# A change to a kernel

A Trainium2 kernel in raw Bass for eight cores. Each change is traced through the code before it is run; then its result is given, and at the end why.

## The inputs

From the reference program:

~~~python
kernel_name = 'mk_seq_postln_d1_jaxref_1024_330853'
def setup_inputs(seed: int = 0):
    np.random.seed(seed)
    _w = jnp.asarray
    def _L0_attn_setup():
        import jax, jax.numpy as jnp
        import numpy as np
        B, N, D_MODEL, H = (4, 2048, 1024, 16)
        key = jax.random.key(seed)
        k1, k2, k3 = jax.random.split(key, 3)
        x = jax.random.normal(k1, (B, N, D_MODEL), dtype=jnp.float32)
        Wqkv = jax.random.normal(k2, (3 * D_MODEL, D_MODEL), dtype=jnp.float32) * 0.02
        bqkv = jnp.zeros((3 * D_MODEL,), dtype=jnp.float32)
        Wo = jax.random.normal(k3, (D_MODEL, D_MODEL), dtype=jnp.float32) * 0.02
        bo = jnp.zeros((D_MODEL,), dtype=jnp.float32)
        return {'x': x, 'Wqkv': Wqkv, 'bqkv': bqkv, 'Wo': Wo, 'bo': bo}
    _L0_attn_in = _L0_attn_setup()
    def _L0_ffn_setup():
        import jax, jax.numpy as jnp
        import numpy as np
        H = 1024
        DFF = 4096
        E_ROUTED = 7
        TOP_K = 2
        def _swiglu(flat, gate_w, up_w, down_w):
            g = flat @ gate_w.T
            up = flat @ up_w.T
            return jax.nn.silu(g) * up @ down_w.T
        key = jax.random.key(seed)
        ks = jax.random.split(key, 8)
        s = 0.02
        return {'x': jax.random.normal(ks[0], (4, 2048, H), jnp.float32), 'shared_up': jax.random.normal(ks[1], (DFF, H), jnp.float32) * s, 'shared_gate': jax.random.normal(ks[2], (DFF, H), jnp.float32) * s, 'shared_down': jax.random.normal(ks[3], (H, DFF), jnp.float32) * s, 'routed_up': jax.random.normal(ks[4], (E_ROUTED, DFF, H), jnp.float32) * s, 'routed_gate': jax.random.normal(ks[5], (E_ROUTED, DFF, H), jnp.float32) * s, 'routed_down': jax.random.normal(ks[6], (E_ROUTED, H, DFF), jnp.float32) * s, 'router_w': jax.random.normal(ks[7], (E_ROUTED, H), jnp.float32) * 0.02}
    _L0_ffn_in = _L0_ffn_setup()
    _d = {
        "L0_attn_x": _L0_attn_in["x"],
        "L0_attn_Wqkv": _L0_attn_in["Wqkv"],
        "L0_attn_bqkv": _L0_attn_in["bqkv"],
        "L0_attn_Wo": _L0_attn_in["Wo"],
        "L0_attn_bo": _L0_attn_in["bo"],
        "L0_ffn_shared_up": _L0_ffn_in["shared_up"],
        "L0_ffn_shared_gate": _L0_ffn_in["shared_gate"],
        "L0_ffn_shared_down": _L0_ffn_in["shared_down"],
        "L0_ffn_routed_up": _L0_ffn_in["routed_up"],
        "L0_ffn_routed_gate": _L0_ffn_in["routed_gate"],
        "L0_ffn_routed_down": _L0_ffn_in["routed_down"],
        "L0_ffn_router_w": _L0_ffn_in["router_w"],
    }
    _x0 = _d["L0_attn_x"]
    _d["L0_attn_x"] = jax.random.normal(jax.random.fold_in(jax.random.key(seed), 1), (4, 4096, 1024), dtype=_x0.dtype)
    del _x0
    return _d
~~~

## The kernel

This version passes the check below. Parts that the changes do not touch are left out, as marked.

~~~python
import numpy as np
import concourse.bass as bass
import concourse.mybir as mybir
from concourse.bass_utils import run_bass_kernel_spmd
F32 = mybir.dt.float32
BF16 = mybir.dt.bfloat16
I32 = mybir.dt.int32
AF = mybir.ActivationFunctionType
ALU = mybir.AluOpType
AX = mybir.AxisListType
B, N, D = 4, 4096, 1024
DFF, NEXP = 4096, 7
TOK = 2048
KC = 8
PAIRS = 8
KT = 32
# ... lines 17 to 22 stand in the diff
CHF = 256
ROW = 3 * KC * CHF
RING = 8
X1N = 12
BLK = 2 * TILES
ITER = PAIRS * QCN * KT
ESN = 4
CONVN = 3
CONV_A = 14
MAIN = [(kind, c) for c in range(8) for kind in (("V", "K", "Q") if c < 4 else ("V", "K"))]
KQ = [m for m in MAIN if m[0] != "V"]
GROUPS = []
for m in MAIN:
    GROUPS.append(m)
    if m in KQ[2:]:
        GROUPS.append(("B", KQ.index(m) - 2))
# ... lines 39 to 45 left out
def build_nc():
    nc = bass.Bass("TRN2", target_bir_lowering=False)
    xt_in = nc.dram_tensor("xt_in", [128, 8, KC, 512], F32, kind="ExternalInput").ap()
    xq = nc.dram_tensor("xq", [TOK, D], F32, kind="ExternalInput").ap()
    wqkv_t = nc.dram_tensor("wqkv_t", [128, PAIRS, 3, KC, 128], F32, kind="ExternalInput").ap()
    wo_t = nc.dram_tensor("wo_t", [128, KC * D], F32, kind="ExternalInput").ap()
    bq_c = nc.dram_tensor("bq_c", [128, 8], F32, kind="ExternalInput").ap()
    bk_c = nc.dram_tensor("bk_c", [128, 8], F32, kind="ExternalInput").ap()
    bo_row = nc.dram_tensor("bo_row", [1, D], F32, kind="ExternalInput").ap()
    bv_row = nc.dram_tensor("bv_row", [1, D], F32, kind="ExternalInput").ap()
    ident32 = nc.dram_tensor("ident32", [128, 128], F32, kind="ExternalInput").ap()
    upper = nc.dram_tensor("upper", [128, 128], F32, kind="ExternalInput").ap()
    grid = nc.dram_tensor("grid", [128, 80], F32, kind="ExternalInput").ap()
    sgt = nc.dram_tensor("sgt", [128, KC, DFF], F32, kind="ExternalInput").ap()
    sut = nc.dram_tensor("sut", [128, KC, DFF], F32, kind="ExternalInput").ap()
    sdt = nc.dram_tensor("sdt", [128, 32, D], F32, kind="ExternalInput").ap()
    wtab = nc.dram_tensor("wtab", [NEXP * NCH * 128, ROW], F32, kind="ExternalInput").ap()
    rw_t = nc.dram_tensor("rw_t", [128, KC, 7], F32, kind="ExternalInput").ap()
    out = nc.dram_tensor("out", [TOK, D], F32, kind="ExternalOutput").ap()
# ... lines 65 to 70 stand in the diff
    bq_s = al("bq_s", [128, 8], F32)
    bk_s = al("bk_s", [128, 8], F32)
    ones_m = al("ones_m", [128, 128], BF16)
    ones_f = al("ones_f", [128, 16], F32)
    upp_s = al("upp_s", [128, 128], BF16)
    grid_s = al("grid_s", [128, 80], F32)
# ... lines 77 to 80 left out
    bob_s = al("bob_s", [128, D], F32)
    bst = al("bst", [128, 2, 12], F32)
    mv = al("mv", [128, NT, 2], F32)
    lnv = al("lnv", [128, NT], F32)
    rstd = al("rstd", [128, NT], F32)
    vecs = al("vecs", [128, 12, NT], F32)
    tok_i = al("tok_i", [128, NT], I32)
    zero_i = al("zero_i", [128, BLK], I32)
    slot_i = al("slot_i", [128, 2, NT], I32)
# ... lines 90 to 93 left out
    widx = al("widx", [128, TILES * NCH], I32)
    esm = al("esm", [128, 4, 8], F32)
    nc.sbuf_base = (nc.sbuf_base + 63) // 64 * 64
    r0 = nc.sbuf_base
    attnT = al("attnT", [128, PAIRS, TOK], BF16)
    xT = al("xT", [128, 8, KC, 512], BF16)
    r0_end = nc.sbuf_base
    nc.sbuf_base = r0
    xg = al("xg", [128, 2, D], BF16)
# ... lines 103 to 105 left out
    y0 = nc.sbuf_base
    ystage = al("ystage", [128, 2, 2, D], F32)
    nc.sbuf_base = y0
    hbuf = al("hbuf", [128, 2, 4, 512], BF16)
    s1b = al("s1b", [128, 4, 512], BF16)
    nc.sbuf_base = r0
# ... lines 112 to 120 left out
    etile = al("etile", [128, TILES, 8], F32)
    eft = al("eft", [128, TILES], F32)
    mbf = al("mbf", [128, NT * 8], BF16)
    assert nc.sbuf_base <= y0
    nc.sbuf_base = r0 + 32768
    acc = al("acc", [128, NT, D], F32)
    assert nc.sbuf_base == r0_end
    a0 = r0_end
    nc.sbuf_base = a0
    wo_s = al("wo_s", [128, KC, D], BF16)
    b0 = nc.sbuf_base
    wg, wu, wd = [], [], []
    for i in range(2):
        wg.append(al(f"wg{i}", [128, KC, 512], BF16))
        wu.append(al(f"wu{i}", [128, KC, 512], BF16))
        wd.append(al(f"wd{i}", [128, 4, D], BF16))
    x1T_base = nc.sbuf_base
    nc.sbuf_base = b0 + 24576
    x1b = al("x1b", [128, X1N, D], BF16)
    assert nc.sbuf_base == x1T_base
    x1T = al("x1T", [128, KC, TOK], BF16)
    a_end = nc.sbuf_base
    assert a_end - a0 == RING * 2 * ROW and a_end <= nc.sbuf_top, (a_end, nc.sbuf_top)
# ... lines 144 to 151 stand in the diff
    q_p = al("q_p", [128, 2, TOK], BF16)
    wqkv_s = al("wqkv_s", [128, 2, 3, KC, 128], BF16)
    es = al("es", [128, ESN, 1024], BF16)
    sq = al("sq", [128, 4, QW], BF16)
    avs = al("avs", [128, 2, QW], F32)
    rcp = al("rcp", [128, QW], F32)
    bvb_s = al("bvb_s", [128, D], BF16)
    assert nc.sbuf_base <= a_end
    pz = nc.psum_base
    pb = [nc.alloc_psum_tensor(f"pb{i}", [128, 512], F32) for i in range(8)]
    nc.psum_base = pz
    pbh = [nc.alloc_psum_tensor(f"pbh{i}", [128, 1024], BF16) for i in range(8)]
# ... lines 164 to 168 left out
    sem = nc.alloc_semaphore
    x_in = [sem(f"x_in{i}") for i in range(8)]
    const_in, constb_in, const_set = sem("const_in"), sem("constb_in"), sem("const_set")
    bvb_in, bob_in = sem("bvb_in"), sem("bob_in")
    wqkv_in = [sem("wqkv_in0"), sem("wqkv_in1")]
    proj_done, proj_copied, sq_set, mx_set = sem("proj_done"), sem("proj_copied"), sem("sq_set"), sem("mx_set")
    mx_step, ln_step, nm_set = sem("mx_step"), sem("ln_step"), sem("nm_set")
    s_done, exp_done, av_done = sem("s_done"), sem("exp_done"), sem("av_done")
    avs_set, rcp_set, attn_set = sem("avs_set"), sem("rcp_set"), sem("attn_set")
    x1d_out = [sem("x1d_out0"), sem("x1d_out1")]
    conv_out = [sem(f"conv_out{i}") for i in range(CONVN)]
    res_in, res_set = sem("res_in"), sem("res_set")
    y_done, z_set, st_set, rstd_set, x1_set = (
        sem("y_done"), sem("z_set"), sem("st_set"), sem("rstd_set"), sem("x1_set"))
    bn_set, ln_set = sem("bn_set"), sem("ln_set")
    x1b_set, xt_done, x1T_set, lg_done = (
        sem("x1b_set"), sem("xt_done"), sem("x1T_set"), sem("lg_done"))
    rt_step, prb_set, rank_done, sort_step = sem("rt_step"), sem("prb_set"), sem("rank_done"), sem("sort_step")
    zero_set, list_out, list_in = sem("zero_set"), sem("list_out"), sem("list_in")
    wg_in, wu_in, wd_in = ([sem(f"{n}{i}") for i in range(2)] for n in ("wg_in", "wu_in", "wd_in"))
    g_done, u_done, silu_set, h_set = sem("g_done"), sem("u_done"), sem("silu_set"), sem("h_set")
    o_done, o_added = sem("o_done"), sem("o_added")
    ring_in = [sem(f"ring_in{i}") for i in range(RING)]
# ... lines 192 to 209 stand in the diff
            n = hp * NG + j
            bank = pb[6 + n % 2]
            if part == 0:
                if n >= 2:
                    t.wait_ge(proj_copied, n - 1)
                if kind == "B":
# ... lines 216 to 218 left out
            if kind == "B":
                mm = t.matmul(bank[:], ones_m[:], sq[:, c % 4, :], start=True, stop=True)
            elif kind == "V":
                for kc in range(KC):
                    mm = t.matmul(bank[:, part * 128:(part + 1) * 128], xT[:, c, kc, part * 128:(part + 1) * 128],
                                  wqkv_s[:, hp % 2, 2, kc, :], start=(kc == 0), stop=(kc == KC - 1))
            else:
                for kc in (2 * part, 2 * part + 1):
                    mm = t.matmul(bank[:], wqkv_s[:, hp % 2, 1 if kind == "K" else 0, kc, :], xT[:, c, kc, :],
                                  start=(kc == 0), stop=(kc == KC - 1))
            if kind == "B" or part == 3:
                mm.then_inc(proj_done, 1)
# ... lines 231 to 234 left out
        for it in range(ITER + 2):
            hp, qc, kt = it // (QCN * KT), it // KT % QCN, it % KT
            if it < ITER:
# ... lines 238 to 241 left out
                for h2 in range(2):
                    hs = slice(h2 * 64, h2 * 64 + 64)
# ... lines 244 to 246 left out
            if it >= 2:
# ... lines 248 to 254 left out
                t.matmul(pb[5][:], V_p[:, pa, ka, 64:192], es[:, ia % ESN, 512:1024],
# ... lines 256 to 264 left out
        for i in range(NT + 3):
            if i < NT:
                if i >= 2:
                    t.wait_ge(z_set, 2 * (i - 1))
                for half in range(2):
                    for kc in range(KC):
                        mm = t.matmul(pb[2 * (i % 2) + half][:], attnT[:, kc, i * 128:(i + 1) * 128],
                                      wo_s[:, kc, half * 512:(half + 1) * 512],
                                      start=(kc == 0), stop=(kc == KC - 1))
                    mm.then_inc(y_done, 1)
            if 2 <= i < NT + 2:
                j = i - 2
                t.wait_ge(x1b_set, j + 1)
                if j >= 2:
                    t.wait_ge(x1T_set, j - 1)
                for kc in range(KC):
                    mm = t.transpose(pbh[4 + j % 2][:, kc * 128:(kc + 1) * 128],
                                     x1b[:, j % X1N, kc * 128:(kc + 1) * 128], idbf[:])
                mm.then_inc(xt_done, 1)
            if i >= 3:
                j = i - 3
                t.wait_ge(x1T_set, j + 1)
                for kc in range(KC):
# ... lines 288 to 327 stand in the diff
                t.matmul(pb[7][:, 128:128 + NT * 8], ones_m[:], mbf[:], start=False, stop=True,
# ... lines 329 to 335 stand in the diff
            t.wait_ge(h_set, s - 1)
            for sub in range(2):
                for kc in range(KC):
                    mm = t.transpose(pbh[2 * sub + s % 2][:, kc * 128:(kc + 1) * 128],
                                     xg[:, sub, kc * 128:(kc + 1) * 128], idbf[:])
                mm.then_inc(g_done if sub == 0 else u_done, 1)
        def routed_down(k):
            tl, c = k // NCH, k % NCH
# ... lines 344 to 350 stand in the diff
            for fb in range(2):
                for sub in range(2):
                    for half in range(2):
                        mm = t.matmul(pb[4 + 2 * sub + half][:], hr[:, k % 2, fb, sub * 128:(sub + 1) * 128],
                                      ring[k % RING][:, 2 * KC * CHF + fb * D + half * 512:2 * KC * CHF + fb * D + half * 512 + 512],
                                      start=(c == 0 and fb == 0), stop=(c == NCH - 1 and fb == 1))
                        if c == NCH - 1 and fb == 1 and half == 1:
                            mm.then_inc(yt_done if sub == 0 else ck_done, 1)
            if c < NCH - 1:
                mm.then_inc(ck_done, 1)
        gathered_transpose(0)
        for k in range(NCK):
            tl, c = k // NCH, k % NCH
            if c == NCH - 1 and tl < TILES - 1:
                gathered_transpose(tl + 1)
            s = chunk_step(k)
            t.wait_ge(ring_in[k % RING], 16 * (k // RING + 1))
            t.wait_ge(h_set, s - 1)
            if c == 0:
                t.wait_ge(h_set, gather_step(tl) + 1)
            for part in range(2):
                for fb in range(2):
                    for kc in range(KC):
                        w0 = (part * KC + kc) * CHF + fb * 128
                        mm = t.matmul(pb[2 * part + s % 2][:, fb * 256:(fb + 1) * 256],
                                      ring[k % RING][:, w0:w0 + 128], xgT[:, tl % 2, kc, :],
                                      start=(kc == 0), stop=(kc == KC - 1))
                mm.then_inc(g_done if part == 0 else u_done, 1)
# ... lines 379 to 384 stand in the diff
        v.memset(ones_f[:], 1.0)
        v.memset(zero_i[:], 0).then_inc(zero_set, 1)
        v.memset(V_p[:, :, :, 64:128], 1.0).then_inc(const_set, 1)
        v.wait_ge(const_set, 1)
        v.wait_ge(const_in, 16 * 3)
        v.wait_ge(bvb_in, 16)
        v.tensor_copy(out=tok_i[:], in_=grid_s[:, g_tok:g_tok + NT]).then_inc(zero_set, 1)
        def evict_projection(hp, j):
            kind, c = GROUPS[j]
            n = hp * NG + j
            bank = pb[6 + n % 2]
# ... lines 396 to 399 left out
            if kind == "V":
                v.tensor_tensor(out=V_p[:, hp % 2, 4 * c:4 * c + 4, :].rearrange("p a (b d) -> p a b d", b=3)[:, :, 0:3:2, :],
# ... lines 402 to 404 left out
                                op=ALU.add).then_inc(proj_copied, 1)
            elif kind == "B":
# ... lines 407 to 411 left out
            else:
                b = KQ.index((kind, c))
                dst = (K_p if kind == "K" else q_p)[:, hp % 2, c * 512:(c + 1) * 512]
                bias = (bk_s if kind == "K" else bq_s)[:, hp:hp + 1]
                v.tensor_scalar(out=dst, in0=bank[:], scalar1=bias, scalar2=None, op0=ALU.add).then_inc(proj_copied, 1)
# ... lines 417 to 420 left out
                v.tensor_tensor(out=sq[:, b % 4, :], in0=dst, in1=dst, op=ALU.mult).then_inc(sq_set, 1)
        def bound(hp):
# ... lines 423 to 426 left out
            v.tensor_tensor(out=mh_s[:, 14:15], in0=mh_s[:, 12:13], in1=mh_s[:, 13:14],
                            op=ALU.mult).then_inc(mx_step, 1)
# ... lines 429 to 431 left out
            v.tensor_scalar(out=nm_s[:, hp % 2:hp % 2 + 1], in0=mh_s[:, 15:16], scalar1=-0.125, scalar2=None,
                            op0=ALU.mult).then_inc(nm_set, 1)
        def evict_attention(n):
# ... lines 435 to 438 left out
            v.tensor_copy(out=avs[:, 0, :], in_=pb[4][:]).then_inc(avs_set, 1)
            v.tensor_copy(out=avs[:, 1, :], in_=pb[5][:]).then_inc(avs_set, 1)
        def scale_attention(n, p):
# ... lines 442 to 446 left out
            if p == 7:
                v.wait_ge(rcp_set, 8 * n + 8)
                v.tensor_tensor(out=attnT[0:64, hp, qs], in0=avs[0:64, 0, :], in1=rcp[0:64, :],
                                op=ALU.mult).then_inc(attn_set, 1)
                v.tensor_tensor(out=attnT[64:128, hp, qs], in0=avs[64:128, 1, :], in1=rcp[64:128, :],
                                op=ALU.mult).then_inc(attn_set, 1)
# ... lines 453 to 469 left out
        def normalise(i):
            v.wait_ge(rstd_set, i + 1)
            v.tensor_scalar(out=acc[:, i, :], in0=acc[:, i, :], scalar1=mv[:, i, 0:1], scalar2=rstd[:, i:i + 1],
                            op0=ALU.subtract, op1=ALU.mult).then_inc(x1_set, 1)
        def evict_x1T(j):
            v.wait_ge(xt_done, j + 1)
            v.tensor_copy(out=x1T[:, :, j * 128:(j + 1) * 128],
                          in_=pbh[4 + j % 2][:].rearrange("p (a b) -> p a b", a=KC)).then_inc(x1T_set, 1)
        for i in range(NT + 3):
            if i < NT:
                v.wait_ge(res_set, i + 1)
                for half in range(2):
                    v.wait_ge(y_done, 2 * i + half + 1)
                    v.tensor_tensor(out=acc[:, i, half * 512:(half + 1) * 512],
                                    in0=acc[:, i, half * 512:(half + 1) * 512],
                                    in1=pb[2 * (i % 2) + half][:], op=ALU.add).then_inc(z_set, 1)
                v.wait_ge(z_set, 2 * i + 2)
# ... lines 487 to 489 left out
                v.bn_stats(out=bst[:, i % 2, 6:12], in_=acc[:, i, 512:1024]).then_inc(bn_set, 1)
                v.wait_ge(bn_set, i + 1)
                v.bn_aggr(out=mv[:, i, :], in_=bst[:, i % 2, :]).then_inc(st_set, 1)
# ... lines 493 to 515 left out
        v.tensor_tensor(out=P, in0=P, in1=vecb(2), op=ALU.mult).then_inc(rt_step, 1)
# ... lines 517 to 521 left out
        v.scalar_tensor_tensor(out=T1, in0=T1, scalar=-64.0, in1=iota64, op0=ALU.mult, op1=ALU.add).then_inc(sort_step, 1)
# ... lines 523 to 527 left out
        v.scalar_tensor_tensor(out=T2, in0=O1, scalar=-2.0, in1=P, op0=ALU.mult, op1=ALU.add).then_inc(rt_step, 1)
# ... lines 529 to 533 left out
        v.scalar_tensor_tensor(out=T1, in0=T1, scalar=-64.0, in1=iota64, op0=ALU.mult, op1=ALU.add).then_inc(sort_step, 1)
# ... lines 535 to 541 left out
        v.tensor_tensor(out=mbf[:].rearrange("p (a b) -> p a b", b=8)[:, :, 0:7], in0=O1, in1=O2,
                        op=ALU.add).then_inc(rt_step, 1)
        v.scalar_tensor_tensor(out=vec(7), in0=vec(3), scalar=1e-9, in1=vec(5), op0=ALU.add,
                               op1=ALU.add).then_inc(sort_step, 1)
# ... lines 546 to 548 left out
        v.tensor_tensor(out=vec(9), in0=vec(3), in1=vec(8), op=ALU.mult).then_inc(sort_step, 1)
        v.tensor_tensor(out=vec(10), in0=vec(5), in1=vec(8), op=ALU.mult).then_inc(sort_step, 1)
        def place_slots():
# ... lines 552 to 554 left out
            v.tensor_copy(out=G, in_=pb[7][:, 128:256].rearrange("p (a b) -> p a b", b=8)[:, :, 0:7]).then_inc(rt_step, 1)
# ... lines 556 to 568 left out
            v.tensor_tensor(out=R, in0=R, in1=I, op=ALU.add).then_inc(sort_step, 1)
            v.wait_ge(rt_step, 16)
            v.tensor_tensor_scan(out=esm[:, 1, 0:7], data0=ones_f[:, 0:7], data1=esm[:, 0, 0:7], initial=0.0,
                                 op0=ALU.mult, op1=ALU.add).then_inc(rt_step, 1)
# ... lines 573 to 575 left out
            v.tensor_tensor(out=etile[:, :, 0:6],
                            in0=grid_s[:, g_tile:g_tile + TILES].unsqueeze(2).broadcast_to([128, TILES, 6]),
                            in1=esm[:, 1, 0:6].unsqueeze(1).broadcast_to([128, TILES, 6]),
                            op=ALU.is_ge).then_inc(sort_step, 1)
            v.wait_ge(rt_step, 18)
            v.tensor_scalar(out=esm[:, 3, 0:7], in0=esm[:, 2, 0:7], scalar1=256.0, scalar2=None,
                            op0=ALU.mult).then_inc(rt_step, 1)
# ... lines 583 to 585 left out
            v.tensor_tensor(out=R, in0=R, in1=esm[:, 3, 0:7].unsqueeze(1).broadcast_to([128, NT, 7]),
                            op=ALU.add).then_inc(rt_step, 1)
            v.wait_ge(sort_step, 15)
            v.scalar_tensor_tensor(out=widx[:].rearrange("p (a b) -> p a b", b=NCH),
                                   in0=eft[:].unsqueeze(2).broadcast_to([128, TILES, NCH]), scalar=float(NCH * 128),
                                   in1=grid_s[:, g_row:g_row + NCH].unsqueeze(1).broadcast_to([128, TILES, NCH]),
                                   op0=ALU.mult, op1=ALU.add).then_inc(sort_step, 1)
            v.wait_ge(rt_step, 20)
            v.tensor_tensor(out=T1, in0=O1, in1=R, op=ALU.mult)
            v.tensor_tensor(out=T2, in0=O2, in1=R, op=ALU.mult).then_inc(rt_step, 1)
# ... lines 596 to 599 left out
            v.tensor_copy(out=slot_i[:], in_=vecs[:, 0:2, :]).then_inc(rt_step, 1)
            v.wait_ge(rt_step, 23)
            v.tensor_scalar(out=lo_i[:], in0=slot_i[:], scalar1=127, scalar2=None, op0=ALU.bitwise_and)
            v.tensor_scalar(out=hi_i[:], in0=slot_i[:], scalar1=7, scalar2=None,
                            op0=ALU.logical_shift_right).then_inc(rt_step, 1)
            v.wait_ge(rt_step, 24)
            v.scalar_tensor_tensor(out=adr_i[:], in0=lo_i[:], scalar=float(BLK), in1=hi_i[:], op0=ALU.mult,
                                   op1=ALU.add).then_inc(rt_step, 1)
        def shared_add(u):
            tc = u % TCN
# ... lines 610 to 635 stand in the diff
            if tl >= 2:
                v.wait_ge(u_done, chunk_step((tl - 1) * NCH - 1) + 1)
            v.tensor_copy(out=xgT[:, tl % 2, :, 0:128], in_=pbh[s % 2][:].rearrange("p (a b) -> p a b", a=KC))
            v.wait_ge(u_done, s + 1)
            v.tensor_copy(out=xgT[:, tl % 2, :, 128:256],
                          in_=pbh[2 + s % 2][:].rearrange("p (a b) -> p a b", a=KC)).then_inc(h_set, 1)
        def evict_tile(tl):
            v.wait_ge(yt_done, tl + 1)
# ... lines 644 to 650 stand in the diff
        evict_gathered(0)
        for k in range(NCK):
            tl, c = k // NCH, k % NCH
            if c == NCH - 1 and tl < TILES - 1:
# ... lines 655 to 661 stand in the diff
                            in0=s1r[:, k % 2].rearrange("p a b -> p (a b)"), in1=pb[2 + s % 2][:],
                            op=ALU.mult).then_inc(h_set, 1)
# ... lines 664 to 691 stand in the diff
            s.wait_ge(mx_step, 2 * hp + 2)
            s.activation(out=mh_s[:, 15:16], in_=mh_s[:, 14:15], func=AF.Ln).then_inc(ln_step, 1)
            s.wait_ge(ln_step, 2 * hp + 1)
            s.activation(out=mh_s[:, 15:16], in_=mh_s[:, 15:16], func=AF.Exp, scale=0.5).then_inc(ln_step, 1)
        bound_root(0)
# ... lines 697 to 707 left out
        for i in range(NT + 1):
            if i < NT:
                s.wait_ge(st_set, i + 1)
                s.activation(out=lnv[:, i:i + 1], in_=mv[:, i, 1:2], func=AF.Ln, bias=eps_s[:]).then_inc(ln_set, 1)
                s.wait_ge(ln_set, i + 1)
                s.activation(out=rstd[:, i:i + 1], in_=lnv[:, i:i + 1], func=AF.Exp, scale=-0.5).then_inc(rstd_set, 1)
            if i >= 1:
                j = i - 1
                s.wait_ge(x1_set, j + 1)
                if j >= X1N:
                    s.wait_ge(x1d_out[0], 16 * (NT - X1N))
                    s.wait_ge(xt_done, j - X1N + 1)
# ... lines 720 to 736 stand in the diff
        for k in range(NCK):
            tl, c = k // NCH, k % NCH
            st = chunk_step(k)
            s.wait_ge(g_done, st + 1)
            if k >= 2:
                s.wait_ge(h_set, chunk_step(k - 2) + 1)
            s.activation(out=s1r[:, k % 2].rearrange("p a b -> p (a b)"), in_=pb[st % 2][:],
                         func=AF.Silu).then_inc(silu_set, 1)
# ... lines 745 to 755 stand in the diff
            for b in range(b0, b1):
                if b >= CONVN:
                    g.wait_ge(conv_out[b % CONVN], 16 * (b // CONVN))
                g.dma_start(out=wbf[b * 128:(b + 1) * 128, :].rearrange("p (a b) -> p a b", b=2048),
                            in_=wtab[b * 128:(b + 1) * 128, :].rearrange("p (a b) -> p a b", b=2048)
                            ).then_inc(conv_out[b % CONVN], 16)
        g.dma_start(out=wqkv_s[:, 0], in_=wqkv_t[:, 0, :, :, :]).then_inc(wqkv_in[0], 16)
        for c in range(8):
            g.dma_start(out=xT[:, c], in_=xt_in[:, c]).then_inc(x_in[c], 16)
            if c == 0:
                g.dma_start(out=bvb_s[:], in_=bass.AP(bv_row.tensor, 0, [[0, 128], [1, D]])).then_inc(bvb_in, 16)
# ... lines 767 to 771 left out
        for hp in range(2, PAIRS):
            g.wait_ge(proj_done, NG * (hp - 1))
            g.dma_start(out=wqkv_s[:, hp % 2], in_=wqkv_t[:, hp, :, :, :]).then_inc(wqkv_in[hp % 2], 16)
            convert((hp - 2) * CONV_A, (hp - 1) * CONV_A)
        g.wait_ge(proj_done, NG * PAIRS)
        for i in range(NT):
            g.dma_start(out=acc[:, i, :], in_=xq[i * 128:(i + 1) * 128, :]).then_inc(res_in, 16)
        g.wait_ge(bob_in, 16)
        for i in range(NT):
# ... lines 781 to 787 stand in the diff
                g.wait_ge(g_done, (fq - 1) * TCN * 4)
            if fq == 1:
                g.wait_ge(xt_done, NT)
                g.wait_ge(x1d_out[0], 16 * (NT - X1N))
                g.wait_ge(x1d_out[1], 16 * X1N)
            g.dma_start(out=wg[par][:], in_=sgt[:, :, fs]).then_inc(wg_in[par], 16)
            if fq >= 2:
                g.wait_ge(u_done, (fq - 1) * TCN * 4)
            g.dma_start(out=wu[par][:], in_=sut[:, :, fs]).then_inc(wu_in[par], 16)
# ... lines 797 to 803 stand in the diff
                g.wait_ge(list_out, 16)
                g.wait_ge(rt_step, 25)
                for k in range(2):
                    for i in range(NT):
                        g.indirect_dma_start(out=slot_d, out_offset=bass.IndirectOffsetOnAxis(adr_i[:, k, i:i + 1], 0),
                                             in_=tok_i[:, i:i + 1], in_offset=None).then_inc(list_out, 16)
# ... lines 810 to 812 left out
        def gather_tokens(tl):
            if tl == 0:
                g.wait_ge(sort_step, 16)
            else:
                g.wait_ge(u_done, gather_step(tl - 1) + 1)
            for sub in range(2):
                g.indirect_dma_start(out=xg[:, sub, :], out_offset=None, in_=x1d,
                                     in_offset=bass.IndirectOffsetOnAxis(list_s[:, 2 * tl + sub:2 * tl + sub + 1], 0),
                                     ).then_inc(xg_in, 16)
        gather_tokens(0)
        for i in range(CONVN):
            g.wait_ge(conv_out[i], 16 * len(range(i, n_conv, CONVN)))
# ... lines 825 to 847 stand in the diff
        y.dma_start(out=grid_s[:], in_=grid).then_inc(const_in, 16)
        y.dma_start(out=bob_s[:], in_=bass.AP(bo_row.tensor, 0, [[0, 128], [1, D]])).then_inc(bob_in, 16)
        for i in range(NT):
# ... lines 851 to 866 stand in the diff
        block.scalar(scalar_program)
        block.gpsimd(gpsimd_program)
        block.sync(sync_program)
    return nc
def _pack_inputs(L0_attn_x, L0_attn_Wqkv, L0_attn_bqkv, L0_attn_Wo, L0_attn_bo,
# ... lines 872 to 893 left out
    bo_row = np.ascontiguousarray(bo.reshape(1, D))
    bv_row = np.ascontiguousarray(bv.reshape(1, D))
    wo_t = np.ascontiguousarray(Wo.T.reshape(KC, 128, D).transpose(1, 0, 2).reshape(128, KC * D))
    def by_k(w):
        return np.ascontiguousarray(np.asarray(w, f32).T.reshape(KC, 128, DFF).transpose(1, 0, 2))
    sgt, sut = by_k(L0_ffn_shared_gate), by_k(L0_ffn_shared_up)
    sdt = np.ascontiguousarray(np.asarray(L0_ffn_shared_down, f32).T.reshape(32, 128, D).transpose(1, 0, 2))
    wtab = np.empty((NEXP, NCH, 128, ROW), f32)
    half = KC * CHF
# ... lines 903 to 918 left out
    shared = dict(wqkv_t=wqkv_t, wo_t=wo_t, bq_c=bq_c, bk_c=bk_c, bo_row=bo_row,
                  bv_row=bv_row, ident32=np.eye(128, dtype=f32),
                  upper=np.triu(np.ones((128, 128), f32), 1), grid=grid,
                  sgt=sgt, sut=sut, sdt=sdt, wtab=wtab, rw_t=rw_t)
# ... lines 923 to 928 left out
        in_maps.append(dict(shared, xt_in=np.ascontiguousarray(xt), xq=np.ascontiguousarray(own)))
# ... lines 930 to 938 left out
~~~

## The check

Each version is built for the chip and then run in the instruction-level simulator with its race detector on. The run must end, and the outputs must be finite and agree with the reference within bounds. A version can fail by a data race, a semaphore race, a deadlock, NaN or inf, wrong values, a read of memory that it has not written, or a refusal by the build. The simulator fills memory that was never written with NaN and refuses most reads of bytes that still belong to an earlier tile.

## Change 1, to the kernel above

~~~diff
--- before.py
+++ after.py
@@ -17,6 +17,7 @@
 QCN, QW = 4, 512
 NT = 16
 FQN = 8
+FA = 6
 TCN = 4
 TILES = (2 * TOK + NEXP * 255) // 256
 NCH = 16
@@ -65,6 +66,7 @@
     wbf = nc.dram_tensor("wbf", [NEXP * NCH * 128, ROW], BF16, kind="Internal").ap()
     x1d = nc.dram_tensor("x1d", [TOK, D], BF16, kind="Internal").ap()
     slot_d = nc.dram_tensor("slot_d", [128 * BLK, 1], I32, kind="Internal").ap()
+    x1td = nc.dram_tensor("x1td", [128, KC, TOK], BF16, kind="Internal").ap()
     ybuf = nc.dram_tensor("ybuf", [TILES * 256, D], F32, kind="Internal").ap()
     al = nc.alloc_sbuf_tensor
     idbf = al("idbf", [128, 128], BF16)
@@ -144,8 +146,21 @@
     nc.sbuf_base = a0
     ring = [al(f"ring{i}", [128, ROW], BF16) for i in range(RING)]
     nc.sbuf_base = a0
-    yg = al("yg", [128, 3, 2, D], F32)
-    outb = al("outb", [128, 3, D], F32)
+    wg2, wu2, wd2 = [], [], []
+    for i in range(2):
+        nc.sbuf_base = a0 + 61440 * i
+        wg2.append(al(f"wg2{i}", [128, KC, 512], BF16))
+        wu2.append(al(f"wu2{i}", [128, KC, 512], BF16))
+        wd2.append(al(f"wd2{i}", [128, 4, D], BF16))
+    outb = al("outb", [128, 2, D], F32)
+    s1e = al("s1e", [128, 4, 512], BF16)
+    assert nc.sbuf_base <= a_end
+    nc.sbuf_base = a0 + 24576
+    x1T2 = al("x1T2", [128, TCN, KC, 512], BF16)
+    assert nc.sbuf_base <= a0 + 61440
+    nc.sbuf_base = r0
+    yg = al("yg", [128, 2, 2, D], F32)
+    assert nc.sbuf_base <= y0
     nc.sbuf_base = b0
     K_p = al("K_p", [128, 2, N], BF16)
     V_p = al("V_p", [128, 2, KT, 192], BF16)
@@ -192,18 +207,26 @@
     xg_in, ck_done = sem("xg_in"), sem("ck_done")
     yt_done, yv_set, ya_set = sem("yt_done"), sem("yv_set"), sem("ya_set")
     y_out = [sem("y_out0"), sem("y_out1")]
-    yg_in = [sem(f"yg_in{i}") for i in range(3)]
+    yg_in = [sem(f"yg_in{i}") for i in range(2)]
+    x1td_out = sem("x1td_out")
+    x1T2_in = [sem(f"x1T2_in{i}") for i in range(TCN)]
+    wg2_in, wu2_in, wd2_in = ([sem(f"{n}{i}") for i in range(2)] for n in ("wg2_in", "wu2_in", "wd2_in"))
     f_set, fst_set, fbn_set, fln_set, frs_set, fo_set = (
         sem("f_set"), sem("fst_set"), sem("fbn_set"), sem("fln_set"), sem("frs_set"), sem("fo_set"))
-    store_out = [sem(f"store_out{i}") for i in range(3)]
+    store_out = [sem(f"store_out{i}") for i in range(2)]
     SH_UNITS = FQN * TCN
-    SH_STEPS = SH_UNITS * 4
+    UA = FA * TCN
+    SA = UA * 4
     NCK = TILES * NCH
+    def shared_step(i):
+        return i if i < SA else i + 17 * TILES
+    def shared_silu(i):
+        return i + 1 if i < SA else i + 1 + NCK
     def chunk_step(k):
         t, c = k // NCH, k % NCH
-        return SH_STEPS + 1 + 17 * t + c + (1 if c == NCH - 1 and t < TILES - 1 else 0)
+        return SA + 1 + 17 * t + c + (1 if c == NCH - 1 and t < TILES - 1 else 0)
     def gather_step(t):
-        return SH_STEPS if t == 0 else SH_STEPS + 17 * t - 1
+        return SA if t == 0 else SA + 17 * t - 1
     def tensor_program(t):
         def project(hp, j, part):
             kind, c = GROUPS[j]
@@ -288,40 +311,59 @@
                     mm = t.matmul(pb[6][:, j * 8:j * 8 + 7], x1T[:, kc, j * 128:(j + 1) * 128], rw_s[:, kc, 0:7],
                                   start=(kc == 0), stop=(kc == KC - 1))
                 mm.then_inc(lg_done, 1)
+        def shared_up(u):
+            fq, tc = u // TCN, u % TCN
+            par = fq % 2
+            w_g, w_u = (wg[par], wu[par]) if fq < FA else (wg2[fq - FA], wu2[fq - FA])
+            if tc == 0:
+                if fq < FA:
+                    t.wait_ge(wg_in[par], 16 * (fq // 2 + 1))
+                    t.wait_ge(wu_in[par], 16 * (fq // 2 + 1))
+                else:
+                    t.wait_ge(wg2_in[fq - FA], 16)
+                    t.wait_ge(wu2_in[fq - FA], 16)
+            if u == 0:
+                t.wait_ge(z_set, 2 * NT)
+            if UA <= u < UA + TCN:
+                t.wait_ge(x1T2_in[tc], 16)
+            for fsub in range(4):
+                st = shared_step(u * 4 + fsub)
+                if st >= 2:
+                    t.wait_ge(h_set, st - 1)
+                for kc in range(KC):
+                    xs = x1T[:, kc, tc * 512:(tc + 1) * 512] if u < UA else x1T2[:, tc, kc, :]
+                    mm = t.matmul(pb[st % 2][:], w_g[:, kc, fsub * 128:(fsub + 1) * 128], xs,
+                                  start=(kc == 0), stop=(kc == KC - 1))
+                mm.then_inc(g_done, 1)
+                for kc in range(KC):
+                    xs = x1T[:, kc, tc * 512:(tc + 1) * 512] if u < UA else x1T2[:, tc, kc, :]
+                    mm = t.matmul(pb[2 + st % 2][:], w_u[:, kc, fsub * 128:(fsub + 1) * 128], xs,
+                                  start=(kc == 0), stop=(kc == KC - 1))
+                mm.then_inc(u_done, 1)
         def shared_down(u):
-            par = (u // TCN) % 2
-            t.wait_ge(h_set, 4 * (u + 1))
-            t.wait_ge(wd_in[par], 16 * (u // TCN // 2 + 1))
+            fq = u // TCN
+            w_d = wd[fq % 2] if fq < FA else wd2[fq - FA]
+            t.wait_ge(h_set, shared_step(4 * u + 3) + 1)
+            if fq < FA:
+                t.wait_ge(wd_in[fq % 2], 16 * (fq // 2 + 1))
+            else:
+                t.wait_ge(wd2_in[fq - FA], 16)
             for o in range(8):
                 ts, half = o // 2, o % 2
                 if u == 0 and o == 0:
                     t.wait_ge(rt_step, 13)
+                if u == UA and o == 0:
+                    t.wait_ge(yv_set, 2 * TILES)
+                    t.wait_ge(ya_set, 2 * TILES)
                 if u * 8 + o >= 4:
                     t.wait_ge(o_added, u * 8 + o - 3)
                 for fsub in range(4):
                     mm = t.matmul(pb[4 + o % 4][:], hbuf[:, u % 2, fsub, ts * 128:(ts + 1) * 128],
-                                  wd[par][:, fsub, half * 512:(half + 1) * 512],
+                                  w_d[:, fsub, half * 512:(half + 1) * 512],
                                   start=(fsub == 0), stop=(fsub == 3))
                 mm.then_inc(o_done, 1)
-        for u in range(SH_UNITS):
-            par, tc = (u // TCN) % 2, u % TCN
-            if tc == 0:
-                t.wait_ge(wg_in[par], 16 * (u // TCN // 2 + 1))
-                t.wait_ge(wu_in[par], 16 * (u // TCN // 2 + 1))
-            if u == 0:
-                t.wait_ge(z_set, 2 * NT)
-            for fsub in range(4):
-                i = u * 4 + fsub
-                if i >= 2:
-                    t.wait_ge(h_set, i - 1)
-                for kc in range(KC):
-                    mm = t.matmul(pb[i % 2][:], wg[par][:, kc, fsub * 128:(fsub + 1) * 128],
-                                  x1T[:, kc, tc * 512:(tc + 1) * 512], start=(kc == 0), stop=(kc == KC - 1))
-                mm.then_inc(g_done, 1)
-                for kc in range(KC):
-                    mm = t.matmul(pb[2 + i % 2][:], wu[par][:, kc, fsub * 128:(fsub + 1) * 128],
-                                  x1T[:, kc, tc * 512:(tc + 1) * 512], start=(kc == 0), stop=(kc == KC - 1))
-                mm.then_inc(u_done, 1)
+        for u in range(UA):
+            shared_up(u)
             if u == 0:
                 t.wait_ge(rt_step, 12)
                 t.matmul(pb[7][:, 0:NT * 8], upp_s[:], mbf[:], start=True, stop=True)
@@ -329,7 +371,7 @@
                          skip_group_check=True).then_inc(rank_done, 1)
             else:
                 shared_down(u - 1)
-        shared_down(SH_UNITS - 1)
+        shared_down(UA - 1)
         def gathered_transpose(tl):
             s = gather_step(tl)
             t.wait_ge(xg_in, 32 * (tl + 1))
@@ -344,7 +386,7 @@
             t.wait_ge(h_set, chunk_step(k) + 1)
             if c == 0:
                 if tl == 0:
-                    t.wait_ge(o_added, SH_UNITS * 8)
+                    t.wait_ge(o_added, UA * 8)
                 else:
                     t.wait_ge(yv_set, 2 * tl)
                     t.wait_ge(ya_set, 2 * tl)
@@ -379,6 +421,11 @@
             if k > 0:
                 routed_down(k - 1)
         routed_down(NCK - 1)
+        for u in range(UA, SH_UNITS):
+            shared_up(u)
+            if u > UA:
+                shared_down(u - 1)
+        shared_down(SH_UNITS - 1)
     def vector_program(v):
         v.memset(eps_s[:], 1e-5)
         v.memset(ones_m[:], 1.0)
@@ -610,26 +657,34 @@
             for o in range(8):
                 ts, half = o // 2, o % 2
                 v.wait_ge(o_done, u * 8 + o + 1)
+                if UA <= u < UA + TCN:
+                    v.wait_ge(f_set, 2 * (tc * 4 + ts) + 2)
                 if u >= TCN:
                     v.wait_ge(o_added, (u - TCN) * 8 + o + 1)
                 else:
                     v.wait_ge(x1b_set, tc * 4 + ts + 1)
                 dst = acc[:, tc * 4 + ts, half * 512:(half + 1) * 512]
                 v.tensor_tensor(out=dst, in0=dst, in1=pb[4 + o % 4][:], op=ALU.add).then_inc(o_added, 1)
-        for u in range(SH_UNITS):
+        def shared_gate(u, fsub):
+            i = u * 4 + fsub
+            st = shared_step(i)
+            v.wait_ge(u_done, st + 1)
+            v.wait_ge(silu_set, shared_silu(i))
+            if u >= 2:
+                v.wait_ge(o_done, (u - 1) * 8)
+            if u == UA and fsub == 0:
+                v.wait_ge(y_out[0], 32 * len(range(0, TILES, 2)))
+            s1 = s1b if u < UA else s1e
+            v.tensor_tensor(out=hbuf[:, u % 2, fsub, :], in0=s1[:, fsub, :], in1=pb[2 + st % 2][:],
+                            op=ALU.mult).then_inc(h_set, 1)
+        for u in range(UA):
             for fsub in range(4):
-                i = u * 4 + fsub
-                v.wait_ge(u_done, i + 1)
-                v.wait_ge(silu_set, i + 1)
-                if u >= 2:
-                    v.wait_ge(o_done, (u - 1) * 8)
-                v.tensor_tensor(out=hbuf[:, u % 2, fsub, :], in0=s1b[:, fsub, :], in1=pb[2 + i % 2][:],
-                                op=ALU.mult).then_inc(h_set, 1)
+                shared_gate(u, fsub)
             if u == 0:
                 place_slots()
             else:
                 shared_add(u - 1)
-        shared_add(SH_UNITS - 1)
+        shared_add(UA - 1)
         def evict_gathered(tl):
             s = gather_step(tl)
             v.wait_ge(g_done, s + 1)
@@ -644,7 +699,7 @@
             if tl >= 2:
                 v.wait_ge(y_out[tl % 2], 32 * (tl // 2))
             if tl == 0:
-                v.wait_ge(o_done, SH_UNITS * 8)
+                v.wait_ge(o_done, UA * 8)
             for half in range(2):
                 v.tensor_copy(out=ystage[:, tl % 2, 0, half * 512:(half + 1) * 512],
                               in_=pb[4 + half][:]).then_inc(yv_set, 1)
@@ -655,7 +710,7 @@
                 evict_gathered(tl + 1)
             s = chunk_step(k)
             v.wait_ge(u_done, s + 1)
-            v.wait_ge(silu_set, SH_STEPS + k + 1)
+            v.wait_ge(silu_set, SA + k + 1)
             if k >= 2:
                 v.wait_ge(ck_done, k - 1)
             v.tensor_tensor(out=hr[:, k % 2].rearrange("p a b -> p (a b)"),
@@ -664,28 +719,46 @@
             if c == 0 and tl > 0:
                 evict_tile(tl - 1)
         evict_tile(TILES - 1)
+        def combine(i):
+            v.wait_ge(yg_in[i % 2], 32 * (i // 2 + 1))
+            v.wait_ge(o_added, (UA - TCN + i // 4 + 1) * 8)
+            v.scalar_tensor_tensor(out=acc[:, i, :], in0=yg[:, i % 2, 0, :], scalar=vecs[:, 9, i:i + 1],
+                                   in1=acc[:, i, :], op0=ALU.mult, op1=ALU.add).then_inc(f_set, 1)
+            v.wait_ge(f_set, 2 * i + 1)
+            v.scalar_tensor_tensor(out=acc[:, i, :], in0=yg[:, i % 2, 1, :], scalar=vecs[:, 10, i:i + 1],
+                                   in1=acc[:, i, :], op0=ALU.mult, op1=ALU.add).then_inc(f_set, 1)
         def finish(i):
             v.wait_ge(frs_set, i + 1)
-            if i >= 3:
-                v.wait_ge(store_out[i % 3], 16 * (i // 3))
-            v.tensor_scalar(out=outb[:, i % 3, :], in0=acc[:, i, :], scalar1=mv[:, i, 0:1], scalar2=rstd[:, i:i + 1],
+            if i >= 2:
+                v.wait_ge(store_out[i % 2], 16 * (i // 2))
+            v.tensor_scalar(out=outb[:, i % 2, :], in0=acc[:, i, :], scalar1=mv[:, i, 0:1], scalar2=rstd[:, i:i + 1],
                             op0=ALU.subtract, op1=ALU.mult).then_inc(fo_set, 1)
-        for i in range(NT):
-            v.wait_ge(yg_in[i % 3], 32 * (i // 3 + 1))
-            v.scalar_tensor_tensor(out=acc[:, i, :], in0=yg[:, i % 3, 0, :], scalar=vecs[:, 9, i:i + 1],
-                                   in1=acc[:, i, :], op0=ALU.mult, op1=ALU.add).then_inc(f_set, 1)
-            v.wait_ge(f_set, 2 * i + 1)
-            v.scalar_tensor_tensor(out=acc[:, i, :], in0=yg[:, i % 3, 1, :], scalar=vecs[:, 10, i:i + 1],
-                                   in1=acc[:, i, :], op0=ALU.mult, op1=ALU.add).then_inc(f_set, 1)
+        def statistics(i):
             v.wait_ge(f_set, 2 * i + 2)
+            v.wait_ge(o_added, (SH_UNITS - TCN + i // 4 + 1) * 8)
             if i >= 2:
                 v.wait_ge(fst_set, i - 1)
             v.bn_stats(out=bst[:, i % 2, 0:6], in_=acc[:, i, 0:512])
             v.bn_stats(out=bst[:, i % 2, 6:12], in_=acc[:, i, 512:1024]).then_inc(fbn_set, 1)
             v.wait_ge(fbn_set, i + 1)
             v.bn_aggr(out=mv[:, i, :], in_=bst[:, i % 2, :]).then_inc(fst_set, 1)
-            if i >= 1:
-                finish(i - 1)
+        for u in range(UA, SH_UNITS):
+            for fsub in range(4):
+                shared_gate(u, fsub)
+                if UA < u <= UA + TCN:
+                    combine((u - UA - 1) * 4 + fsub)
+                if u >= SH_UNITS - 2:
+                    i = (u - SH_UNITS + 2) * 4 + fsub
+                    statistics(i)
+                    if i >= 1:
+                        finish(i - 1)
+            if u > UA:
+                shared_add(u - 1)
+        for i in range(8, NT):
+            if i == 12:
+                shared_add(SH_UNITS - 1)
+            statistics(i)
+            finish(i - 1)
         finish(NT - 1)
     def scalar_program(s):
         def bound_root(hp):
@@ -720,17 +793,21 @@
                 s.copy(out=x1b[:, j % X1N, :], in_=acc[:, j, :]).then_inc(x1b_set, 1)
         s.wait_ge(rt_step, 3)
         s.activation(out=prb[:, :, 0:7], in_=lgt[:, :, 0:7], func=AF.Exp).then_inc(prb_set, 1)
-        for i in range(SH_STEPS):
-            s.wait_ge(g_done, i + 1)
-            if i >= 4:
-                s.wait_ge(h_set, i - 3)
-            s.activation(out=s1b[:, i % 4, :], in_=pb[i % 2][:], func=AF.Silu).then_inc(silu_set, 1)
+        def shared_silu_step(i):
+            st = shared_step(i)
+            s.wait_ge(g_done, st + 1)
+            if 4 <= i < SA or i >= SA + 4:
+                s.wait_ge(h_set, st - 3)
+            s1 = s1b if i < SA else s1e
+            s.activation(out=s1[:, i % 4, :], in_=pb[st % 2][:], func=AF.Silu).then_inc(silu_set, 1)
+        for i in range(SA):
+            shared_silu_step(i)
         def evict_tile(tl):
             s.wait_ge(ck_done, (tl + 1) * NCH)
             if tl >= 2:
                 s.wait_ge(y_out[tl % 2], 32 * (tl // 2))
             if tl == 0:
-                s.wait_ge(o_done, SH_UNITS * 8)
+                s.wait_ge(o_done, UA * 8)
             for half in range(2):
                 s.copy(out=ystage[:, tl % 2, 1, half * 512:(half + 1) * 512],
                        in_=pb[6 + half][:]).then_inc(ya_set, 1)
@@ -745,11 +822,18 @@
             if c == 0 and tl > 0:
                 evict_tile(tl - 1)
         evict_tile(TILES - 1)
-        for i in range(NT):
+        def root(i):
             s.wait_ge(fst_set, i + 1)
             s.activation(out=lnv[:, i:i + 1], in_=mv[:, i, 1:2], func=AF.Ln, bias=eps_s[:]).then_inc(fln_set, 1)
             s.wait_ge(fln_set, i + 1)
             s.activation(out=rstd[:, i:i + 1], in_=lnv[:, i:i + 1], func=AF.Exp, scale=-0.5).then_inc(frs_set, 1)
+        s.wait_ge(ck_done, NCK)
+        for i in range(SA, SH_UNITS * 4):
+            shared_silu_step(i)
+            if i >= SH_UNITS * 4 - 8:
+                root(i - SH_UNITS * 4 + 8)
+        for i in range(8, NT):
+            root(i)
     def gpsimd_program(g):
         n_conv = NEXP * NCH
         def convert(b0, b1):
@@ -781,7 +865,7 @@
             g.wait_ge(res_in, 16 * NT)
             g.tensor_tensor(out=acc[:, i, :], in0=acc[:, i, :], in1=bob_s[:], op=ALU.add).then_inc(res_set, 1)
         g.wait_ge(attn_set, PAIRS * 8)
-        for fq in range(FQN):
+        for fq in range(FA):
             par = fq % 2
             fs = slice(fq * 512, (fq + 1) * 512)
             if fq >= 2:
@@ -797,7 +881,7 @@
             if fq >= 2:
                 g.wait_ge(o_done, (fq - 1) * TCN * 8)
             g.dma_start(out=wd[par][:], in_=sdt[:, 4 * fq:4 * fq + 4, :]).then_inc(wd_in[par], 16)
-            convert(6 * CONV_A + fq * (n_conv - 6 * CONV_A) // FQN, 6 * CONV_A + (fq + 1) * (n_conv - 6 * CONV_A) // FQN)
+            convert(6 * CONV_A + fq * (n_conv - 6 * CONV_A) // FA, 6 * CONV_A + (fq + 1) * (n_conv - 6 * CONV_A) // FA)
             if fq == 1:
                 g.wait_ge(zero_set, 2)
                 g.dma_start(out=slot_d.rearrange("(p b) o -> p (b o)", p=128), in_=zero_i[:]).then_inc(list_out, 16)
@@ -825,23 +909,31 @@
         for k in range(NCK):
             tl, c = k // NCH, k % NCH
             if k < 3:
-                g.wait_ge(o_done, (FQN - 1) * TCN * 8)
+                g.wait_ge(o_done, (FA - 1) * TCN * 8)
             elif k < RING:
-                g.wait_ge(o_done, SH_UNITS * 8)
+                g.wait_ge(o_done, UA * 8)
+                g.wait_ge(x1td_out, 16)
             else:
                 g.wait_ge(ck_done, k - RING + 1)
             g.indirect_dma_start(out=ring[k % RING][:], out_offset=None, in_=wbf,
                                  in_offset=bass.IndirectOffsetOnAxis(widx[:, k:k + 1], 0)).then_inc(ring_in[k % RING], 16)
             if c == 9 and tl < TILES - 1:
                 gather_tokens(tl + 1)
+        for n in range(2):
+            fs = slice((FA + n) * 512, (FA + n + 1) * 512)
+            g.wait_ge(ck_done, (NCK - RING + 2, NCK - 1)[n])
+            g.dma_start(out=wg2[n][:], in_=sgt[:, :, fs]).then_inc(wg2_in[n], 16)
+            g.dma_start(out=wu2[n][:], in_=sut[:, :, fs]).then_inc(wu2_in[n], 16)
+            g.dma_start(out=wd2[n][:], in_=sdt[:, 4 * (FA + n):4 * (FA + n) + 4, :]).then_inc(wd2_in[n], 16)
+        g.wait_ge(ck_done, NCK)
         for i in range(2):
             g.wait_ge(y_out[i], 32 * len(range(i, TILES, 2)))
         for i in range(NT):
-            if i >= 3:
-                g.wait_ge(f_set, 2 * (i - 2))
+            if i >= 2:
+                g.wait_ge(f_set, 2 * (i - 1))
             for k in range(2):
-                g.indirect_dma_start(out=yg[:, i % 3, k, :], out_offset=None, in_=ybuf,
-                                     in_offset=bass.IndirectOffsetOnAxis(slot_i[:, k, i:i + 1], 0)).then_inc(yg_in[i % 3], 16)
+                g.indirect_dma_start(out=yg[:, i % 2, k, :], out_offset=None, in_=ybuf,
+                                     in_offset=bass.IndirectOffsetOnAxis(slot_i[:, k, i:i + 1], 0)).then_inc(yg_in[i % 2], 16)
     def sync_program(y):
         y.dma_start(out=bq_s[:], in_=bq_c).then_inc(const_in, 16)
         y.dma_start(out=bk_s[:], in_=bk_c).then_inc(const_in, 16)
@@ -851,16 +943,23 @@
             y.wait_ge(x1b_set, i + 1)
             y.dma_start(out=x1d[i * 128:(i + 1) * 128, :], in_=x1b[:, i % X1N, :]
                         ).then_inc(x1d_out[0 if i < NT - X1N else 1], 16)
+        y.wait_ge(x1T_set, NT)
+        y.dma_start(out=x1td, in_=x1T[:]).then_inc(x1td_out, 16)
         for tl in range(TILES):
+            if tl == TILES - 1:
+                y.wait_ge(x1td_out, 16)
+                y.wait_ge(ck_done, NCK - RING + 5)
+                for tc in range(TCN):
+                    y.dma_start(out=x1T2[:, tc], in_=x1td[:, :, tc * 512:(tc + 1) * 512]).then_inc(x1T2_in[tc], 16)
             y.wait_ge(yv_set, 2 * (tl + 1))
             y.dma_start(out=ybuf[tl * 256:tl * 256 + 128, :], in_=ystage[:, tl % 2, 0, :]).then_inc(y_out[tl % 2], 16)
             y.wait_ge(ya_set, 2 * (tl + 1))
             y.dma_start(out=ybuf[tl * 256 + 128:tl * 256 + 256, :], in_=ystage[:, tl % 2, 1, :]).then_inc(y_out[tl % 2], 16)
         for i in range(NT):
             y.wait_ge(fo_set, i + 1)
-            y.dma_start(out=out[i * 128:(i + 1) * 128, :], in_=outb[:, i % 3, :]).then_inc(store_out[i % 3], 16)
-        for i in range(3):
-            y.wait_ge(store_out[i], 16 * len(range(i, NT, 3)))
+            y.dma_start(out=out[i * 128:(i + 1) * 128, :], in_=outb[:, i % 2, :]).then_inc(store_out[i % 2], 16)
+        for i in range(2):
+            y.wait_ge(store_out[i], 16 * len(range(i, NT, 2)))
     with nc.Block() as block:
         block.tensor(tensor_program)
         block.vector(vector_program)
~~~

### Trace

1. Hunks in order.
   - Constants: `FA = 6`. DRAM: `x1td`.
   - SBUF: `wg2/wu2/wd2`, `outb` (2 slots), `s1e`, `x1T2` over the ring; `yg` (2 slots) at `r0`.
   - Semaphores: `x1td_out`, `x1T2_in`, `wg2_in` and siblings; `yg_in` and `store_out` shrink to two.
   - Numbering: `shared_step`, `shared_silu`, `chunk_step`, `gather_step` from `SA`.
   - Tensor: shared units 24..31 move behind the routed chunks, on banks 0–7.
   - Vector: `shared_gate`, `combine`, `statistics`, `finish` interleave.
   - Scalar: `shared_silu_step` and `root`.
   - Pool: six shared weight loads, ring waits, late weight loads, two-slot `yg` gathers.
   - Sync: `x1td` store, `x1T2` load, two-slot stores.

2. Layout, as offsets from `a0`. `ROW` = 6144, so a ring slot is 12288 bytes and the region is 98304. `wg2[0]/wu2[0]/wd2[0]` fill 0–24576 (slots 0, 1). `x1T2` is 32768 bytes, 24576–57344 (slots 2–4), below the asserted 61440. The second weight set fills 61440–86016 (slots 5, 6). `outb` is 8192 bytes to 94208 and `s1e` 4096 to 98304, exactly `a_end`, so that assertion holds with equality. `yg` takes 16384 bytes at `r0`, asserted below `y0`. `xg` is 4096 and three lines are left out; the printed indexing gives `xgT` 8192, `s1r` 2048 and `hr` 2048, so `y0` = `r0`+16384 and the assertion is met.

3. Step numbers. `TILES` = 5881//256 = 22, `NCK` = 352, `SA` = 96. `gather_step(0)` = 96, `chunk_step(0)` = 97, and the last chunk is 97+357+15 = 469. `shared_step(96)` = 96+374 = 470, with no gap. Each step raises `g_done`, `u_done` and `h_set` once, gathers included. Silu counts skip gathers: the first late one is 96+352+1 = 449, equal to `shared_silu(96)`.

4. Does a late matmul overwrite an unread bank? Step 470 waits `h_set` ≥ 469, so step 468, the previous user of banks 0 and 2, was evicted. Step 471 waits 470, which covers step 469. For banks 4–7, unit 24 waits `yv_set` and `ya_set` ≥ 44, all 22 tiles evicted by both engines. After that `o_added` ≥ `u*8+o-3` guards each bank four outputs later.

5. Can late weights land on a ring slot still being read? Chunk k raises `ck_done` to k+1 (for c = 15 the sub 1 matmul does it). The last users of slots 0, 1 are chunks 344, 345; the pool waits 346. Slots 5, 6 end with 349, 350; it waits 351. `x1T2` covers slots 2–4, chunks 346–348; sync waits 352-8+5 = 349. `s1e` in slot 7 follows `s.wait_ge(ck_done, NCK)`. The matmuls complete in program order, per the Trainium skill's TensorE page, so each count covers earlier chunks. `outb` is written only after late matmuls, hence later still. Every boundary is exact.

6. Is `x1T` still intact when saved? Sync waits `x1T_set` ≥ 16, then stores all of it. Ring slots 5–7 reach into it; k = 3..7 waits both `o_done` ≥ 192 and `x1td_out` ≥ 16. Slots 0–2 stop at 36864, below `x1T` at 65536; they cover `wo_s` and part of weight set 0, whose last user is fq 4, and the wait is `o_done` ≥ 160 = 20 units. Sync rereads `x1td` after the same semaphore's full 16, and each `x1T2` quarter has its own semaphore awaited by the tensor engine for units 24–27. Units 28–31 reuse those quarters.

7. `hbuf` aliases `ystage[:, 0]` and is written again at unit 24. Could the store of tile 20 still be reading? `v.wait_ge(y_out[0], 32 * len(range(0, TILES, 2)))` asks 352 = 11×32, both halves of every even tile. Tile 21 lies in `ystage[:, 1]`, which `hbuf` does not reach, and `s1e` replaces the overlapping `s1b`. For `s1e` reuse, i = 100 waits `h_set` ≥ 471, so step 470 was consumed.

8. `yg` lies over `xg`, `xgT`, `s1r`, `hr`. The pool waits `ck_done` ≥ 352 and both `y_out`, so all their readers finished and `ybuf` is complete. Slot reuse at i = 2 waits `f_set` ≥ 2, which is `combine(0)`; at i = 15, 28, which is `combine(13)`. The counts 32 per pair match `32 * (i // 2 + 1)`, and no later pair starts before the earlier is consumed.

9. Does accumulation order on `acc` hold? Unit 25 runs `combine(0..3)` between its gates, then `shared_add(24)` waits `f_set` up to 8: met. Unit 28 combines 12..15, then `shared_add(27)` asks 32: met. Statistics 0..3 at unit 30 ask `o_added` 232, reached after `shared_add(28)` at unit 29. Statistics 4..7 ask 240, from the end of unit 30; 8..11 ask 248, from unit 31; 12 follows `shared_add(31)`, 256.

10. Is there a waiting cycle? At unit 30, scalar runs silu 120, then `root(0)` waits `fst_set` 1. Vector gates step 120 from that silu, then runs `statistics(0)`: it proceeds. Next silu 121, gate, `statistics(1)`, then `finish(0)` on `frs_set` 1, already produced. At i = 8 `finish(7)` uses `root(7)`, in the interleaved part. Vector's `combine(0)` needs the pool, which by then waits only on finished chunks and stores. `shared_up(26)` follows `shared_down(24)`, whose banks drain in `shared_add(24)` before gate 26. Sync's wait on 349 precedes tile 21's store, but tile 20's is already issued.

11. Remaining counts. Conversion: 84 + 6·28//6 = 112 blocks. `finish` at i = 2 waits `store_out` 16, and eight stores per slot give the final 128. `wg_in[par]` reaches 48 for fq 4 and 5. The fp32 to bf16 loads stay on the pool, as the Trainium skill's DMA page requires for casts, while sync moves bf16 to bf16. The left-out pool lines near the slot list cannot be judged; nothing printed makes them depend on `FQN`.

12. The riskiest new access is the unit-24 write of `hbuf` over `ystage`, closed by the `y_out[0]` wait, next to the `x1T2` load, closed by `ck_done` 349. All counts traced agree with their producers, so the forecast is that the version passes.

Verdict before the run: it passes the check (chance of passing: 88 in 100).

### Result

The version passed the check. It also gave the right result on a Trainium2 chip.

## Why change 1 passed

A near version deadlocked:

~~~text
DeadlockException: Deadlock detected!
simulate(): machine quiescent with 5 timeline(s) still parked — deadlock:
  Core 0: DVE waits for an instruction of its own.
  Core 0: DVE is stuck at I-33747 (EventSemaphore, just before kernel.py:725): o_added (Sem164) is 192 and must be >= 200. DVE I-33780 (TensorTensor, kernel.py:667) would add 1, but comes 33 instructions after this wait, on the same engine; 63 more instructions would add to it.
[cut]
~~~

From that version to this one:

~~~diff
--- before.py
+++ after.py
@@ -658,5 +658,5 @@
                 ts, half = o // 2, o % 2
                 v.wait_ge(o_done, u * 8 + o + 1)
-                if u >= SH_UNITS - TCN:
+                if UA <= u < UA + TCN:
                     v.wait_ge(f_set, 2 * (tc * 4 + ts) + 2)
                 if u >= TCN:
@@ -722,5 +722,5 @@
         def combine(i):
             v.wait_ge(yg_in[i % 2], 32 * (i // 2 + 1))
-            v.wait_ge(o_added, (UA + i // 4 + 1) * 8)
+            v.wait_ge(o_added, (UA - TCN + i // 4 + 1) * 8)
             v.scalar_tensor_tensor(out=acc[:, i, :], in0=yg[:, i % 2, 0, :], scalar=vecs[:, 9, i:i + 1],
                                    in1=acc[:, i, :], op0=ALU.mult, op1=ALU.add).then_inc(f_set, 1)
~~~

The riskiest place is `acc`, which two late sums update on VectorE. The code's program order puts `combine(0..3)` between the gates of unit 25, before that unit's closing `shared_add(24)`. So combine may ask only for sums already made.

It does: `v.wait_ge(o_added, (UA - TCN + i // 4 + 1) * 8)` asks (24-4+0+1)*8 = 168 at i = 0 and 192 at i = 15. `shared_add(UA - 1)` has already brought `o_added` to 24*8 = 192.

The near version asked (24+0+1)*8 = 200. Its message shows `o_added` at 192, DVE waiting for an instruction of its own, and the first add 33 instructions later. With 63 more that is 64 adds, the eight late units. The parked wait is the one in `combine(0)`: the hunk above starts at line 722, so the `o_added` wait is line 724, just before the `scalar_tensor_tensor` of line 725 that the message names, and i = 0 is the first to ask 200. An engine cannot pass a wait that only its own later instructions can satisfy; code order and the message both state it.

The other changed line completes the order. `if UA <= u < UA + TCN` makes units 24 to 27 wait for `f_set` 2 to 32, so each add follows both combines on its tile. The near version put that wait on units 28 to 31. The Trainium skill's VectorE page says the DRAIN after each op does not make a same-engine read-after-write safe.

The trace in hindsight. The forecast was right. Steps 9 and 10 carried it: 9 recounted the `f_set` waits (8 for unit 24, 32 for unit 27) and the 232 to 256 of the statistics, and 10 looked for a waiting cycle. Both left out the `o_added` wait inside `combine`, the very line the near version broke; step 10 tied `combine(0)` only to the pool. That wait closes at 168 to 192. Step 11 left the omitted pool lines near the slot list open; the passing run settles them for the simulator, and the chip run gave the right result too.

To carry over. When a loop is split so that accumulations move behind another phase, recount each wait on the accumulation counter against what its own engine has issued by that point, and check that the wait ordering the two writers sits on the first unit that follows.
